# A change to a kernel

A Trainium2 kernel in raw Bass. Each change is traced through the code before it is run; then its result is given, and at the end why.

## The inputs

From the reference program:

~~~python
kernel_name = 'mk_flamingo_gated_d2_seqx_r8_99fe43'
~~~

The reference program's inputs, by name, type and shape:

~~~text
x: float32 [4, 512, 128]
ctx_1024: float32 [4, 77, 128]
g_xattn: float32 [2]
g_ffn: float32 [2]
L0_xattn_Wq: float32 [128, 128]
L0_xattn_bq: float32 [128]
L0_xattn_Wkv: float32 [128, 256]
L0_xattn_bkv: float32 [256]
L0_xattn_Wp: float32 [128, 128]
L0_xattn_bp: float32 [128]
L0_ffn_router_W: float32 [128, 8]
L0_ffn_router_b: float32 [8]
L0_ffn_ln_g: float32 [8, 128]
L0_ffn_ln_b: float32 [8, 128]
L0_ffn_W1: float32 [8, 128, 512]
L0_ffn_b1: float32 [8, 512]
L0_ffn_W2: float32 [8, 512, 128]
L0_ffn_b2: float32 [8, 128]
L1_xattn_wq: float32 [128, 128]
L1_xattn_bq: float32 [128]
L1_xattn_wk: float32 [128, 128]
L1_xattn_bk: float32 [128]
L1_xattn_wv: float32 [128, 128]
L1_xattn_bv: float32 [128]
L1_xattn_wo: float32 [128, 128]
L1_xattn_bo: float32 [128]
L1_ffn_gate_w: float32 [8, 128]
L1_ffn_correction_bias: float32 [8]
L1_ffn_Wg: float32 [8, 128, 64]
L1_ffn_Wu: float32 [8, 128, 64]
L1_ffn_Wd: float32 [8, 64, 128]
L1_ffn_Wg_s: float32 [128, 64]
L1_ffn_Wu_s: float32 [128, 64]
L1_ffn_Wd_s: float32 [64, 128]
~~~

## The kernel

This version passes the check below. Parts that the changes do not touch are left out, as marked.

~~~python
import concourse.bass as bass
from concourse import mybir
from contextlib import ExitStack
F32 = mybir.dt.float32
F32R = mybir.dt.float32r
I32 = mybir.dt.int32
ALU = mybir.AluOpType
ACT = mybir.ActivationFunctionType
AX = mybir.AxisListType
HP = 64
P = 128
B = 4
T = 4
Q = T * P
L = 2
S = 77
HD = 8
G = 4
HG = 4
H = G * HG
GW = HG * HD
KG = HG * S
C = -(-KG // P)
E = 8
FF = 512
FC = FF // P
I1 = 64
PAIRS = E // 2
EPS = 1e-5
SCALE = 1.0 / float(HD) ** 0.5
ROUTED_SCALE = 2.5
RSQRT_GUESS = 0x5F3759DF
N = B * Q
R = N + P
NT = (2 * N + E * (P - 1)) // P
W1_AT, W2_AT, B1_AT, B2_AT = 0, FF, 2 * FF, 2 * FF + FC
WW = B2_AT + P
R_BK, R_BQ, R_BV, R_B1, R_LNG, R_LNB, R_GW = 0, 8, 16, 18, 50, 58, 66
ROWS = 74
CH = [(c * P) % S for c in range(C)]
def build(nc, I, out):
    ctx = ExitStack()
    with ctx:
        def sb(name, shape, dt=F32):
            return ctx.enter_context(nc.sbuf_tensor(name, shape, dt))
        def sem(name):
            return ctx.enter_context(nc.semaphore(name))
        X = sb("X", [P, B * T, P])
# ... lines 49 to 84 left out
        Z = sb("Z", [P, 2, G, Q], F32R)
# ... lines 86 to 113 left out
        before = sb("before", [P, T + 1, E])
# ... lines 115 to 156 left out
        ps = ctx.enter_context(nc.psum_tensor("ps", [P, 8, 512], F32))
        S0, O, D, F, RB = 0, 2, 3, 4, 7
        KB = (O, D, F + 2, RB)
        K1 = 3 * GW + H
        QB = (F, F + 2, F + 1, F)
        G3, U3, C3, Y3 = 0, F, F + 2, O
        TX, HB, YB = 0, 2, 4
        xs_dram = nc.dram_tensor("expert_rows", [(E + 1) * R, P], F32).ap()
        y_dram = nc.dram_tensor("expert_out", [NT * P, P], F32).ap()
# ... lines 166 to 198 left out
        LN = L * B
        block = ctx.enter_context(nc.Block())
        def tails(eng, experts, done):
            eng.wait_ge(table_sb, 1)
            for e in experts:
                row = eng.value_load(tailI[0:1, e:e + 1], min_val=0, max_val=E * R)
                eng.dma_start(xs_dram[bass.ds(row, P), :], zero[:, :]).then_inc(done, 16)
        @block.sync
        def _(sp):
            def load_x(b):
                sp.dma_start(X[:, T * b:T * (b + 1), :],
                             I["x"][b].rearrange("(t p) d -> p t d", p=P)).then_inc(x_in[b], 16)
# ... lines 211 to 236 left out
            def load_tile(i, ring):
                row = sp.value_load(offsetI[0:1, bass.ds(i, 1)], min_val=0, max_val=E * R)
                sp.dma_start(xg[:, ring, :], xs_dram[bass.ds(row, P), :]).then_inc(xg_in[ring], 16)
# ... lines 240 to 245 left out
            def store_tile(i, ring):
                sp.wait_ge(yo_sb, i + 1)
                sp.dma_start(y_dram[bass.ds(i * P, P), :], yo[:, ring, :]).then_inc(y_st[ring], 16)
# ... lines 249 to 268 left out
        def _(pool):
            n = [0]
            def link(ins):
                n[0] += 1
                ins.then_inc(pstep, 1)
                pool.wait_ge(pstep, n[0])
# ... lines 275 to 321 left out
            def keys(s):
                l, b = divmod(s, B)
                pool.wait_ge(k_sb, G * (l + 1))
                if s >= 2:
                    pool.wait_ge(s_ps, G * C * (s - 1))
                for g in range(G):
                    o = K4[:, s % 2, g, 0:KG].rearrange("p (h k) -> p h k", h=HG)
                    k = kst[:, l, g, S * b:S * (b + 1)]
                    pool.tensor_tensor(o, k.unsqueeze(1).broadcast_to([P, HG, S]),
                                       maskK[:, g, :].unsqueeze(2).broadcast_to([P, HG, S]),
                                       ALU.mult).then_inc(k4_ready, 1)
                pool.wait_ge(k4_ready, G * (s + 1))
            def add_bias(s):
                l, b = divmod(s, B)
                pool.wait_ge(bpx_sb, l + 1)
                pool.wait_ge(xn_ready, s + 1)
                xb = X[:, T * b:T * (b + 1), :]
                pool.tensor_tensor(xb, xb, bpx[:, l, :].unsqueeze(1).broadcast_to([P, T, P]), ALU.add).then_inc(bias_sb, 1)
                pool.wait_ge(bias_sb, s + 1)
            def q_lower(s, g):
                pool.wait_ge(qh_sb, G * s + g + 1)
                z = Z[GW:2 * GW, s % 2, g, :]
                pool.tensor_tensor(z, qf[GW:2 * GW, g, :], z.bitcast(F32), ALU.subtract).then_inc(z_sb, 1)
                pool.wait_ge(z_sb, G * s + g + 1)
            def scatter(b):
                for t in range(T):
                    if t == 0:
                        pool.wait_ge(row_sb, b + 1)
                    for k in range(2):
                        pool.indirect_dma_start(
                            out=xs_dram, in_=xh[:, b % 2, t, :], in_offset=None,
                            out_offset=bass.IndirectOffsetOnAxis(ap=rowI[:, k, b, t:t + 1], axis=0),
                        ).then_inc(scattered[b], 16)
                pool.wait_ge(scattered[b], 16 * 2 * T)
# ... lines 356 to 379 left out
            def gather(b):
                for t in range(T):
                    for k, dst in enumerate((y1, y2)):
                        pool.indirect_dma_start(
                            out=dst[:, T * b + t, :], in_=y_dram, out_offset=None,
                            in_offset=bass.IndirectOffsetOnAxis(ap=getI[:, k, T * b + t:T * b + t + 1], axis=0),
                        ).then_inc(gathered[b], 16)
                pool.wait_ge(gathered[b], 16 * 2 * T)
# ... lines 388 to 394 left out
            for s in range(B, 2 * B - 1):
                for g in range(G):
                    q_lower(s + 1, g)
                if s == B:
                    gather(3)
                else:
                    add_bias(s + 1)
                if s + 2 < 2 * B:
                    keys(s + 2)
        @block.scalar
        def _(eng):
# ... lines 406 to 432 left out
            def key_rows(l):
                for g in range(G):
                    eng.wait_ge(k_ps, G * l + g + 1)
                    bias = cols[:, R_BK + G * l + g:R_BK + G * l + g + 1]
                    eng.activation(kst[:, l, g, :], ps[:, KB[g], 0:B * S], ACT.Identity, bias=bias)
                    third = slice(2 * GW, 3 * GW)
                    eng.activation(khi[third, g, :], ps[third, KB[g], 0:B * S], ACT.Identity,
                                   bias=bias[third]).then_inc(kh_sb, 1)
            key_rows(0)
            def x_copy(s):
                eng.wait_ge(xt_ps, s + 1)
                eng.activation(xT[:, :], ps[:, F, :], ACT.Copy).then_inc(xt_sb, 1)
            def q_upper(s, g):
                l = s // B
                eng.wait_ge(q_ps, G * s + g + 1)
                if s >= 2:
                    eng.wait_ge(s_ps, G * C * (s - 1))
                if s >= 1:
                    eng.wait_ge(z_sb, G * (s - 1) + g + 1)
                bias = cols[:, R_BQ + G * l + g:R_BQ + G * l + g + 1]
                eng.activation(Z[0:3 * GW, s % 2, g, :], ps[0:3 * GW, QB[g], :], ACT.Identity, bias=bias[0:3 * GW])
                eng.activation(qf[GW:2 * GW, g, :], ps[GW:2 * GW, QB[g], :], ACT.Identity,
                               bias=bias[GW:2 * GW]).then_inc(qh_sb, 1)
            def m_rows(s):
                eng.wait_ge(mt_ps, s + 1)
                if s >= 2:
                    eng.wait_ge(s_ps, G * C * (s - 1))
                eng.activation(Z[3 * GW:3 * GW + H, s % 2, :, :],
                               ps[3 * GW:3 * GW + H, F, :].unsqueeze(1).broadcast_to([H, G, Q]),
                               ACT.Copy).then_inc(mz_sb, 1)
            def exps(s, c, g):
                i = G * C * s + G * c + g
                n = C * s + c
                eng.wait_ge(s_ps, i + 1)
                if n >= 2 and g == 0:
                    eng.wait_ge(pv_done, n - 1)
                eng.activation(Pr[:, n % 2, g, :], ps[:, S0 + i % 2, :], ACT.Exp, scale=SCALE).then_inc(p_sb, 1)
            def route_copy(b):
                eng.wait_ge(xa_ps, b + 1)
                eng.activation(xaT[:, :], ps[:, RB, :], ACT.Copy).then_inc(xa_sb, 1)
            def route_exp(b):
                eng.wait_ge(dif_sb, b + 1)
                eng.activation(e2[:, :], t4[:, :], ACT.Exp).then_inc(e2_sb, 1)
            def scale_w1(s):
                eng.wait_ge(b1_ps, s + 1)
                for e in (2 * s, 2 * s + 1):
                    w = w12[:, e, W1_AT:W1_AT + FF]
                    eng.activation(w, w, ACT.Copy, scale=cols[:, R_LNG + e:R_LNG + e + 1]).then_inc(w1_scaled, 1)
            def mix_copy(b):
                eng.wait_ge(t3_ps, b + 1)
                eng.activation(x3T[:, b, :], ps[:, RB, :], ACT.Copy).then_inc(t3_sb, 1)
            def mix_exp(b):
                eng.wait_ge(l3_sb, b + 1)
                eng.activation(ex[:, :, :], lw[:, :, :], ACT.Exp).then_inc(e3_sb, 1)
            def mix_gates(b):
                eng.wait_ge(c3_ps, b + 1)
                at = b % 2 * HP
                eng.activation(cwT[at:at + E, b // 2, :], ps[at:at + E, RB, :], ACT.Copy).then_inc(c3h_sb, 1)
            def mix_silu(i):
                eng.wait_ge(g_ps, i + 1)
                if i >= 2:
                    eng.wait_ge(su_sb, i - 1)
                eng.activation(sg[:, i % 2, :], ps[:, G3 + i % 2, :], ACT.Silu).then_inc(sg_sb, 1)
            def attention(l):
                s0 = l * B
                x_copy(s0)
                for g in range(G):
                    q_upper(s0, g)
                m_rows(s0)
                for s in range(s0, s0 + B):
                    more, prev = s + 1 < s0 + B, s > s0
                    p = s - s0 - 1
                    for i in range(G * C):
                        exps(s, i // G, i % G)
                        if more and i == 1:
                            x_copy(s + 1)
                        if more and i == 3:
                            q_upper(s + 1, 0)
                            q_upper(s + 1, 1)
                        if prev and i == 7:
                            (route_copy if l == 0 else mix_copy)(p)
                        if more and i == 7:
                            q_upper(s + 1, 2)
                            q_upper(s + 1, 3)
                        if l == 1 and prev and i == 7:
                            mix_exp(p)
                    if more:
                        m_rows(s + 1)
                    if l == 0:
                        if prev:
                            route_exp(p)
                        scale_w1(s)
                    elif prev:
                        mix_gates(p)
            attention(0)
            route_copy(B - 1)
            route_exp(B - 1)
            tails(eng, range(1, E, 2), tails_act)
            key_rows(1)
            def gelu(i, par, ring):
                eng.wait_ge(h_ps, i + 1)
                if not isinstance(i, int) or i >= 2:
                    eng.wait_ge(y_ps, i - 1)
                for c in range(FC):
                    ins = eng.activation(hid[:, par, c, :], ps[:, HB + par, P * c:P * (c + 1)], ACT.Gelu,
                                         bias=wcur[:, ring, B1_AT + c:B1_AT + c + 1])
                ins.then_inc(a_sb, 1)
            gelu(0, 0, 0)
            with eng.Fori(0, (NT - 3) // 4) as k:
                for u in range(1, 5):
                    gelu(k * 4 + u, u % 2, u % 4)
            gelu(NT - 2, (NT - 2) % 2, (NT - 2) % 4)
            gelu(NT - 1, (NT - 1) % 2, (NT - 1) % 4)
            attention(1)
            PA = PAIRS + 1
            for i in range(2):
                mix_silu(i)
            mix_copy(B - 1)
            mix_exp(B - 1)
            for i in range(2, PA):
                mix_silu(i)
            mix_gates(B - 1)
            for i in range(PA, B * PA):
                mix_silu(i)
        @block.tensor
        def _(pe):
            def mm(o, w, x, start=True, stop=True):
                return nc.tensor.matmul(o, w, x, start=start, stop=stop)
            pe.wait_ge(pstep, 2)
            pe.wait_ge(rows_in, 16 * 12)
            nc.tensor.transpose(ps[:, F, 0:ROWS], rows[:, :], ident[0:ROWS, 0:ROWS]).then_inc(cols_ps, 1)
            pe.wait_ge(ctx_in, 16)
            for b in range(B):
                ins = nc.tensor.transpose(ps[:, F + 1, S * b:S * (b + 1)], ctx_sb[:, b, :], ident[0:S, 0:S])
            ins.then_inc(ctx_ps, 1)
            def key_products(l):
                pe.wait_ge(prep_sb, l + 1)
                for g in range(G):
                    mm(ps[:, KB[g], 0:B * S], wkS[:, l, g, :], ctxT[:, :, 0, :]).then_inc(k_ps, 1)
                mm(ps[:, S0, 0:P], bvb[:, l, :], wp[:, l, :]).then_inc(bv_ps, 1)
                pe.wait_ge(kh_sb, G * (l + 1))
                pe.wait_ge(bpx_sb, l + 1)
            key_products(0)
            def front_x(s):
                pe.wait_ge(xn_ready, s + 1)
                if s % B:
                    pe.wait_ge(mz_sb, s)
                for t in range(T):
                    ins = nc.tensor.transpose(ps[:, F, P * t:P * (t + 1)], xn[:, T * (s % B) + t, :], ident[:, :])
                ins.then_inc(xt_ps, 1)
            def front_v(s):
                l, b = divmod(s, B)
                pe.wait_ge(wv_sb, l + 1)
                rep = ctxT[:, b, :, :].rearrange("p r k -> p (r k)")
                for c in range(C):
                    ins = mm(ps[:, F + 1, P * c:P * (c + 1)], rep[:, CH[c]:CH[c] + P], wv[:, l, :])
                ins.then_inc(v_ps, 1)
            def front_q(s, g):
                l = s // B
                if g == 0:
                    pe.wait_ge(xt_sb, s + 1)
                if g == 1 and 2 <= s < B:
                    pe.wait_ge(b1_sb, s - 1)
                if g == 2:
                    pe.wait_ge(v_sb, s + 1)
                if g == 3:
                    pe.wait_ge(qh_sb, G * s + 1)
                mm(ps[:, QB[g], :], wqS[:, l, g, :], xT[:, :]).then_inc(q_ps, 1)
            def front_mx(s, t):
                for g in range(G):
                    j = G * t + g
                    if t == 0:
                        pe.wait_ge(k4_ready, G * s + g + 1)
                    if t == 0:
                        pe.wait_ge(z_sb, G * s + g + 1)
                    if j < 3:
                        pe.wait_ge(qh_sb, G * (s + 1))
                    else:
                        pe.wait_ge(mx_done, T * G * s + j - 2)
                    mm(ps[:, F + j % 3, 0:KG], Z[0:3 * GW, s % 2, g, P * t:P * (t + 1)],
                       K4[0:3 * GW, s % 2, g, 0:KG]).then_inc(mx_ps, 1)
            def front_m(s):
                pe.wait_ge(mx_done, T * G * (s + 1))
                for t in range(T):
                    ins = mm(ps[:, F, P * t:P * (t + 1)], mpad[:, t, :], ident[:, :])
                ins.then_inc(mt_ps, 1)
            def scores(s, c, g):
                i = G * C * s + G * c + g
                if c == 0 and g == 0:
                    pe.wait_ge(mz_sb, s + 1)
                if i >= 2:
                    pe.wait_ge(p_sb, i - 1)
                mm(ps[:, S0 + i % 2, :], K4[0:K1, s % 2, g, P * c:P * (c + 1)],
                   Z[0:K1, s % 2, g, :]).then_inc(s_ps, 1)
            def pv(s, c):
                n = C * s + c
                pe.wait_ge(p_sb, G * (n + 1))
                if c == 0:
                    pe.wait_ge(v_sb, s + 1)
                    if s:
                        pe.wait_ge(res_done, s)
                for bank, w in ((O, V4[:, s % 2, c, :]), (D, maskV[:, c, :])):
                    for g in range(G):
                        cols_g = slice(GW * g, GW * (g + 1))
                        ins = nc.tensor.matmul(ps[cols_g, bank, :], w[:, cols_g], Pr[:, n % 2, g, :],
                                               start=c == 0, stop=c == C - 1, tile_position=(0, GW * g))
                ins.then_inc(pv_done, 1)
            def w1_bias(s):
                pe.wait_ge(mx_done, T * G * min(s + 2, B))
                pe.wait_ge(w1_in, 16 * E)
                for e in (2 * s, 2 * s + 1):
                    for c in range(FC):
                        i = FC * (e % 2) + c
                        ins = mm(ps[:, F + 2, i:i + 1], w12[:, e, W1_AT + P * c:W1_AT + P * (c + 1)], cols[:, R_LNB + e:R_LNB + e + 1])
                ins.then_inc(b1_ps, 1)
            def project(s):
                pe.wait_ge(ot_sb, s + 1)
                for t in range(T):
                    ins = mm(ps[:, D, P * t:P * (t + 1)], oT[:, P * t:P * (t + 1)], wpx[:, s // B, :])
                ins.then_inc(proj_ps, 1)
            def transposed(bank, src, done):
                for t in range(T):
                    ins = nc.tensor.transpose(ps[:, bank, P * t:P * (t + 1)], src(t), ident[:, :])
                ins.then_inc(done, 1)
            def route_x(b):
                pe.wait_ge(xa_ready, b + 1)
                if b:
                    pe.wait_ge(row_sb, b)
                transposed(RB, lambda t: xa[:, t, :], xa_ps)
            def route_logits(b):
                pe.wait_ge(xa_sb, b + 1)
                for t in range(T):
                    ins = mm(ps[:, RB, E * t:E * (t + 1)], xaT[:, P * t:P * (t + 1)], rw[:, :])
                ins.then_inc(lg_ps, 1)
            def route_places(b):
                pe.wait_ge(both_sb, b + 1)
                mm(ps[:, RB, 0:T * E], earlier[:, :], both[:, :, :].rearrange("p t e -> p (t e)"), True, False)
                mm(ps[:, RB, 0:T * E], ones[:, :], before[:, 0:T, :].rearrange("p t e -> p (t e)"),
                   False, True).then_inc(place_ps, 1)
            def mix_x(b):
                pe.wait_ge(n3_ready, b + 1)
                if b:
                    pe.wait_ge(c3l_sb, b)
                else:
                    pe.wait_ge(get_sb, 1)
                transposed(RB, lambda t: xn[:, T * b + t, :], t3_ps)
            def mix_logits(b):
                pe.wait_ge(t3_sb, b + 1)
                for t in range(T):
                    ins = mm(ps[:, RB, E * t:E * (t + 1)], x3T[:, b, P * t:P * (t + 1)], cols[:, R_GW:R_GW + E])
                ins.then_inc(l3_ps, 1)
            def mix_gates(b):
                pe.wait_ge(c3_sb, b + 1)
                transposed(RB, lambda t: gpad[:, t, :], c3_ps)
            def mix_pair(i):
                b, a = divmod(i, PAIRS + 1)
                if i >= 2:
                    pe.wait_ge(sg_sb, i - 1)
                mm(ps[:, G3 + i % 2, :], wg1[:, a, :], x3T[:, b, :]).then_inc(g_ps, 1)
                if i >= 2:
                    pe.wait_ge(su_sb, i - 1)
                mm(ps[:, U3 + i % 2, :], wu1[:, a, :], x3T[:, b, :]).then_inc(u_ps, 1)
                if a < PAIRS:
                    if a == 0:
                        pe.wait_ge(c3l_sb, b + 1)
                    if i:
                        pe.wait_ge(h3_sb, i)
                    half = slice(b % 2 * HP, b % 2 * HP + HP)
                    mm(ps[:, C3, :], pickr[half, a, :], cwT[half, b // 2, :]).then_inc(c_ps, 1)
            def mix_out(b):
                pe.wait_ge(h3_sb, (b + 1) * (PAIRS + 1))
                if b >= 2:
                    pe.wait_ge(x_out, b - 1)
                for t in range(T):
                    for a in range(PAIRS + 1):
                        ins = mm(ps[:, Y3 + b % 2, P * t:P * (t + 1)], hT[:, b % 2 * (PAIRS + 1) + a, P * t:P * (t + 1)],
                                 wd1[:, a, :], a == 0, a == PAIRS)
                ins.then_inc(y3_ps, 1)
            def attention(l):
                s0 = l * B
                front_x(s0)
                front_v(s0)
                for g in range(G):
                    front_q(s0, g)
                for t in range(T):
                    front_mx(s0, t)
                front_m(s0)
                for s in range(s0, s0 + B):
                    n, more, prev = s + 1, s + 1 < s0 + B, s > s0
                    p = s - s0 - 1
                    scores(s, 0, 0)
                    scores(s, 0, 1)
                    if more:
                        front_x(n)
                    scores(s, 0, 2)
                    scores(s, 0, 3)
                    if more:
                        front_v(n)
                        front_q(n, 0)
                    if prev:
                        project(s - 1)
                    if more:
                        front_q(n, 1)
                    scores(s, 1, 0)
                    scores(s, 1, 1)
                    pv(s, 0)
                    scores(s, 1, 2)
                    scores(s, 1, 3)
                    if prev:
                        (route_x if l == 0 else mix_x)(p)
                    if more:
                        front_q(n, 2)
                        front_q(n, 3)
                    if prev:
                        (route_logits if l == 0 else mix_logits)(p)
                    if more:
                        front_mx(n, 0)
                    scores(s, 2, 0)
                    if more:
                        front_mx(n, 1)
                    scores(s, 2, 1)
                    pv(s, 1)
                    if more:
                        front_mx(n, 2)
                    scores(s, 2, 2)
                    if more:
                        front_mx(n, 3)
                    scores(s, 2, 3)
                    if more:
                        front_m(n)
                    pv(s, 2)
                    if prev:
                        (route_places if l == 0 else mix_gates)(p)
                    if l == 0:
                        w1_bias(s)
                project(s)
            attention(0)
            route_x(B - 1)
            route_logits(B - 1)
            route_places(B - 1)
            pe.wait_ge(row_sb, B)
            mm(ps[:, RB, 0:E], ones[:, :], before[:, T, :]).then_inc(count_ps, 1)
            pe.wait_ge(attw1_in, 16 * 4)
            pe.wait_ge(res_done, B)
            for i in range(4):
                ins = nc.tensor.transpose(ps[:, F + 1, P * i:P * (i + 1)], wnat[:, i, :], ident[:, :])
            ins.then_inc(wt_ps, 1)
            key_products(1)
            def tile_x(i, par, ring, turn):
                pe.wait_ge(xg_in[ring], (turn + 1) * 16)
                if not isinstance(i, int) or i >= 2:
                    pe.wait_ge(xg_sb, i - 1)
                nc.tensor.transpose(ps[:, TX + par, 0:P], xg[:, ring, :], ident[:, :]).then_inc(t_ps, 1)
            def tile_hidden(i, par, ring):
                pe.wait_ge(xg_sb, i + 1)
                pe.wait_ge(wc_sb, i + 1)
                if not isinstance(i, int) or i >= 2:
                    pe.wait_ge(a_sb, i - 1)
                for c in range(FC):
                    ins = mm(ps[:, HB + par, P * c:P * (c + 1)], wcur[:, ring, W1_AT + P * c:W1_AT + P * (c + 1)],
                             xgT[:, par, :])
                ins.then_inc(h_ps, 1)
            def tile_out(i, par, ring):
                pe.wait_ge(a_sb, i + 1)
                if not isinstance(i, int) or i >= 2:
                    pe.wait_ge(yo_sb, i - 1)
                for c in range(FC):
                    ins = mm(ps[:, YB + par, 0:P], hid[:, par, c, :],
                             wcur[:, ring, W2_AT + P * c:W2_AT + P * (c + 1)], c == 0, c == FC - 1)
                ins.then_inc(y_ps, 1)
            tile_x(0, 0, 0, 0)
            tile_x(1, 1, 1, 0)
            tile_hidden(0, 0, 0)
            for u in range(1, 5):
                tile_x(u + 1, (u + 1) % 2, (u + 1) % 4, (u + 1) // 4)
                tile_hidden(u, u % 2, u % 4)
                tile_out(u - 1, (u - 1) % 2, (u - 1) % 4)
            with pe.Fori(1, (NT - 3) // 4) as k:
                for u in range(1, 5):
                    tile_x(k * 4 + (u + 1), (u + 1) % 2, (u + 1) % 4, k + (u + 1) // 4)
                    tile_hidden(k * 4 + u, u % 2, u % 4)
                    tile_out(k * 4 + (u - 1), (u - 1) % 2, (u - 1) % 4)
            i = NT - 2
            tile_x(i + 1, (i + 1) % 2, (i + 1) % 4, (i + 1) // 4)
            tile_hidden(i, i % 2, i % 4)
            tile_out(i - 1, (i - 1) % 2, (i - 1) % 4)
            i = NT - 1
            tile_hidden(i, i % 2, i % 4)
            tile_out(i - 1, (i - 1) % 2, (i - 1) % 4)
            tile_out(i, i % 2, i % 4)
            pe.wait_ge(yo_sb, NT)
            attention(1)
            PA = PAIRS + 1
            pe.wait_ge(m1w_in, M1W)
            pe.wait_ge(p_sb, G * C * LN)
            pe.wait_ge(res_done, LN)
            mix_pair(0)
            mix_pair(1)
            mix_x(B - 1)
            mix_logits(B - 1)
            for i in range(2, PA):
                mix_pair(i)
            mix_gates(B - 1)
            for b in range(1, B):
                for i in range(b * PA, (b + 1) * PA):
                    mix_pair(i)
                    if i == b * PA:
                        mix_out(b - 1)
            mix_out(B - 1)
        @block.vector
        def _(dve):
            n = [0]
            def link(ins):
                n[0] += 1
                ins.then_inc(dstep, 1)
                dve.wait_ge(dstep, n[0])
            def rsqrt(m):
                v, y, t = ve[:, 0:m], rs[:, 0:m], rt[:, 0:m]
                link(dve.tensor_scalar(y.bitcast(I32), v.bitcast(I32), -0.5, float(RSQRT_GUESS),
                                       ALU.mult, ALU.add))
                for _ in range(3):
                    link(dve.scalar_tensor_tensor(out=t, in0=y, scalar=-0.5, in1=y, op0=ALU.mult, op1=ALU.mult))
                    link(dve.tensor_tensor(t, t, v, ALU.mult))
                    link(dve.scalar_tensor_tensor(out=y, in0=t, scalar=1.5, in1=y, op0=ALU.add, op1=ALU.mult))
            def moments(m, src):
                for t in range(m):
                    ins = dve.bn_stats(st6w[:, t, :], src(t))
                link(ins)
                for t in range(m):
                    ins = dve.bn_aggr(mv[:, t, :], st6w[:, t, :])
                link(ins)
                link(dve.tensor_scalar(ve[:, 0:m], mv[:, 0:m, 1], EPS, None, ALU.add))
            def scaled(m, dst, src, at=0):
                for t in range(m):
                    ins = dve.tensor_scalar(dst(t), src(t), mv[:, t, 0:1], rs[:, at + t:at + t + 1], ALU.subtract, ALU.mult)
                return ins
            def norm(m, dst, src):
                moments(m, src)
                rsqrt(m)
                return scaled(m, dst, src)
            def ranks(x, m, into):
                k = [P, T, m, m]
                a, c = cmpa[:, 0:T * m * m], cmpb[:, 0:T * m * m]
                shaped = a.rearrange("p (t i j) -> p t i j", t=T, i=m)
                link(dve.tensor_tensor(shaped, x.unsqueeze(2).broadcast_to(k), x.unsqueeze(3).broadcast_to(k), ALU.subtract))
                link(dve.scalar_tensor_tensor(out=c, in0=a, scalar=0.0, in1=tri[m][:, :, :, :].rearrange("p t i j -> p (t i j)"),
                                              op0=ALU.is_ge, op1=ALU.mult))
                link(dve.scalar_tensor_tensor(out=a, in0=a, scalar=0.0, in1=c, op0=ALU.is_gt, op1=ALU.max))
                link(dve.tensor_reduce(into, shaped, AX.X, ALU.add))
            dve.memset(wkS[:, :, :, 3 * GW:P], 0.0)
            dve.memset(wqS[:, :, :, 3 * GW:P], 0.0)
            link(dve.memset(K4[:, :, :, KG:C * P].bitcast(F32), 0.0))
            dve.wait_ge(x_in[0], 16)
            norm(T, lambda t: xn[:, t, :], lambda t: X[:, t, :]).then_inc(xn_ready, 1)
            for b in range(1, B):
                dve.wait_ge(x_in[b], 16)
            norm(3 * T, lambda t: xn[:, T + t, :], lambda t: X[:, T + t, :]).then_inc(xn_ready, 3)
            dve.wait_ge(cols_ps, 1)
            link(dve.tensor_copy(cols[:, :], ps[:, F, 0:ROWS]))
# ... lines 892 to 896 left out
            def stack(l, wk, wq):
                for dst, src in ((wkS, wk), (wqS, wq)):
                    for g in range(G):
                        dve.tensor_copy(dst[:, l, g, 0:3 * GW].rearrange("p (r h d) -> p r h d", r=3, h=HG),
                                        src(g).unsqueeze(1).broadcast_to([P, 3, HG, HD]))
                return dve.tensor_copy(bvb[:, l, :], cols[:, R_BV + l:R_BV + l + 1].broadcast_to([P, P]))
            def lower_keys(l):
                for g in range(G):
                    dve.wait_ge(kh_sb, G * l + g + 1)
                    k = kst[2 * GW:3 * GW, l, g, :]
                    dve.tensor_tensor(k, k, khi[2 * GW:3 * GW, g, :].bitcast(F32), ALU.subtract).then_inc(k_sb, 1)
                dve.wait_ge(tg_sb, 1)
                dve.tensor_scalar(wpx[:, l, :], wp[:, l, :], tg[:, l:l + 1], None, ALU.mult)
                dve.wait_ge(bv_ps, l + 1)
                link(dve.tensor_tensor(bpb[:, l, :], ps[:, S0, 0:P], bpb[:, l, :], ALU.add))
                dve.tensor_scalar(bpx[:, l, :], bpb[:, l, :], tg[:, l:l + 1], None, ALU.mult).then_inc(bpx_sb, 1)
# ... lines 913 to 916 left out
            dve.wait_ge(consts, 1)
            def v_mask(s):
                dve.wait_ge(v_ps, s + 1)
                if s >= 2:
                    dve.wait_ge(pv_done, C * (s - 1))
                dve.tensor_tensor(V4[:, s % 2, :, :], ps[:, F + 1, 0:C * P].rearrange("p (c n) -> p c n", c=C),
                                  maskV[:, :, :], ALU.mult).then_inc(v_sb, 1)
            def maxima(s, t):
                for g in range(G):
                    j = G * t + g
                    dve.wait_ge(mx_ps, T * G * s + j + 1)
                    at = 3 * GW + HG * g
                    dve.tensor_reduce(mpad[:, t, at:at + HG], ps[:, F + j % 3, 0:KG].rearrange("p (h k) -> p h k", h=HG),
                                      AX.X, ALU.max).then_inc(mx_done, 1)
            def normalise(s):
                dve.wait_ge(pv_done, C * (s + 1))
                link(dve.reciprocal(rden[:, :], ps[:, D, :]))
                if s:
                    dve.wait_ge(proj_ps, s)
                dve.tensor_tensor(oT[:, :], ps[:, O, :], rden[:, :], ALU.mult).then_inc(ot_sb, 1)
            def residual(s):
                l, b = divmod(s, B)
                xb = X[:, T * b:T * (b + 1), :]
                dve.wait_ge(proj_ps, s + 1)
                dve.wait_ge(bias_sb, s + 1)
                ins = dve.tensor_tensor(xb, xb, ps[:, D, :].rearrange("p (t n) -> p t n", t=T), ALU.add)
                ins.then_inc(res_done, 1)
            def b1_copy(s):
                dve.wait_ge(b1_ps, s + 1)
                j = R_B1 + 2 * FC * s
                dve.tensor_tensor(w12[:, 2 * s:2 * s + 2, B1_AT:B1_AT + FC],
                                  ps[:, F + 2, 0:2 * FC].rearrange("p (e c) -> p e c", e=2),
                                  cols[:, j:j + 2 * FC].rearrange("p (e c) -> p e c", e=2), ALU.add).then_inc(b1_sb, 1)
            def route_norms(b):
                dve.wait_ge(res_done, b + 1)
                if b >= 2:
                    dve.wait_ge(scattered[b - 2], 16 * 2 * T)
                moments(T, lambda t: X[:, T * b + t, :])
                link(dve.scalar_tensor_tensor(out=ve[:, T:2 * T], in0=ve[:, 0:T], scalar=EPS, in1=mv[:, 0:T, 1],
                                              op0=ALU.mult, op1=ALU.add))
                rsqrt(2 * T)
                scaled(T, lambda t: xa[:, t, :], lambda t: X[:, T * b + t, :]).then_inc(xa_ready, 1)
                link(scaled(T, lambda t: xh[:, b % 2, t, :], lambda t: X[:, T * b + t, :], T))
                xb = X[:, T * b:T * (b + 1), :]
                link(dve.scalar_tensor_tensor(out=xb, in0=xa[:, :, :], scalar=tg[:, 2:3], in1=xb,
                                              op0=ALU.mult, op1=ALU.add))
            def route_choice(b):
                dve.wait_ge(lg_ps, b + 1)
                link(dve.tensor_tensor(lg[:, :, :], ps[:, RB, 0:T * E].rearrange("p (t e) -> p t e", t=T),
                                       rb[:, :].unsqueeze(1).broadcast_to([P, T, E]), ALU.add))
                dve.tensor_reduce(l1[:, :], lg[:, :, :], AX.X, ALU.max)
                ranks(lg[:, :, :], E, rank[:, :, :])
                dve.tensor_scalar(both[:, :, :], rank[:, :, :], 2.0, None, ALU.is_lt)
                dve.tensor_scalar(first[:, b, :, :], rank[:, :, :], 0.0, None, ALU.is_equal)
                link(dve.tensor_scalar(second[:, b, :, :], rank[:, :, :], 1.0, None, ALU.is_equal))
                dve.wait_ge(e2_sb, b) if b else None
                link(dve.tensor_tensor(lw[:, :, :], second[:, b, :, :], lg[:, :, :], ALU.mult))
                link(dve.tensor_reduce(t4[:, :], lw[:, :, :], AX.X, ALU.add))
                dve.tensor_tensor(t4[:, :], t4[:, :], l1[:, :], ALU.subtract).then_inc(dif_sb, 1)
                if b:
                    link(dve.tensor_copy(before[:, 0, :], before[:, T, :]))
                for t in range(T):
                    ins = dve.tensor_tensor(before[:, t + 1, :], before[:, t, :], both[:, t, :], ALU.add)
                    if t + 1 < T:
                        link(ins)
                ins.then_inc(both_sb, 1)
            def route_rows(b):
                dve.wait_ge(place_ps, b + 1)
                link(dve.tensor_tensor(place[:, b, :, :], ps[:, RB, 0:T * E].rearrange("p (t e) -> p t e", t=T),
                                       region[:, :].unsqueeze(1).broadcast_to([P, T, E]), ALU.add))
                dve.tensor_tensor(lw[:, :, :], first[:, b, :, :], place[:, b, :, :], ALU.mult)
                link(dve.tensor_tensor(ex[:, :, :], second[:, b, :, :], place[:, b, :, :], ALU.mult))
                dve.tensor_reduce(rowF[:, 0, :], lw[:, :, :], AX.X, ALU.add)
                link(dve.tensor_reduce(rowF[:, 1, :], ex[:, :, :], AX.X, ALU.add))
                dve.tensor_copy(rowI[:, :, b, :], rowF[:, :, :]).then_inc(row_sb, 1)
                dve.wait_ge(e2_sb, b + 1)
                link(dve.tensor_scalar(l1[:, :], e2[:, :], 1.0, None, ALU.add))
                link(dve.reciprocal(l1[:, :], l1[:, :]))
                link(dve.tensor_scalar(w_first[:, b, :], l1[:, :], tg[:, 2:3], None, ALU.mult))
                link(dve.tensor_tensor(w_second[:, b, :], w_first[:, b, :], e2[:, :], ALU.mult))
            def mix_norm(b):
                dve.wait_ge(res_done, B + b + 1)
                norm(T, lambda t: xn[:, T * b + t, :], lambda t: X[:, T * b + t, :]).then_inc(n3_ready, 1)
            def mix_logits(b):
                dve.wait_ge(l3_ps, b + 1)
                dve.tensor_scalar(lw[:, :, :], ps[:, RB, 0:T * E].rearrange("p (t e) -> p t e", t=T),
                                  -1.0, 88.0, ALU.mult, ALU.min).then_inc(l3_sb, 1)
            def mix_choice(b):
                dve.wait_ge(e3_sb, b + 1)
                link(dve.tensor_scalar(ex[:, :, :], ex[:, :, :], 1.0, None, ALU.add))
                link(dve.reciprocal(ex[:, :, :], ex[:, :, :]))
                link(dve.tensor_tensor(lg[:, :, :], ex[:, :, :], cb[:, :].unsqueeze(1).broadcast_to([P, T, E]), ALU.add))
                two = lg[:, :, :].rearrange("p t (g e) -> p t g e", e=2)
                link(dve.tensor_tensor(gsc[:, :, :], two[:, :, :, 0], two[:, :, :, 1], ALU.add))
                ranks(gsc[:, :, :], E // 2, rank[:, :, 0:E // 2])
                link(dve.tensor_scalar(gsc[:, :, :], rank[:, :, 0:E // 2], 2.0, None, ALU.is_lt))
                link(dve.tensor_tensor(two, two, gsc[:, :, :].unsqueeze(3).broadcast_to([P, T, E // 2, 2]), ALU.mult))
                ranks(lg[:, :, :], E, rank[:, :, :])
                link(dve.tensor_scalar(rank[:, :, :], rank[:, :, :], 4.0, None, ALU.is_lt))
                link(dve.tensor_tensor(ex[:, :, :], ex[:, :, :], rank[:, :, :], ALU.mult))
                link(dve.tensor_reduce(t4[:, :], ex[:, :, :], AX.X, ALU.add))
                link(dve.tensor_scalar(t4[:, :], t4[:, :], 1e-20, None, ALU.add))
                link(dve.reciprocal(t4[:, :], t4[:, :]))
                link(dve.tensor_scalar(t4[:, :], t4[:, :], ROUTED_SCALE, None, ALU.mult))
                at = b % 2 * HP
                dve.tensor_tensor(gpad[:, :, at:at + E], ex[:, :, :], t4[:, :].unsqueeze(2).broadcast_to([P, T, E]),
                                  ALU.mult).then_inc(c3_sb, 1)
            def mix_gates(b):
                dve.wait_ge(c3h_sb, b + 1)
                at = b % 2 * HP
                dve.tensor_tensor(cwT[at + 32:at + 32 + E, b // 2, :], ps[at:at + E, RB, :],
                                  cwT[at:at + E, b // 2, :].bitcast(F32),
                                  ALU.subtract).then_inc(c3l_sb, 1)
            def mix_pair(i):
                b, a = divmod(i, PAIRS + 1)
                h = hT[:, b % 2 * (PAIRS + 1) + a, :]
                dve.wait_ge(sg_sb, i + 1)
                dve.wait_ge(u_ps, i + 1)
                if b >= 2:
                    dve.wait_ge(y3_ps, b - 1)
                dve.tensor_tensor(h, sg[:, i % 2, :], ps[:, U3 + i % 2, :], ALU.mult).then_inc(su_sb, 1)
                dve.wait_ge(su_sb, i + 1)
                if a < PAIRS:
                    dve.wait_ge(c_ps, b * PAIRS + a + 1)
                    dve.tensor_tensor(h, h, ps[:, C3, :], ALU.mult).then_inc(h3_sb, 1)
                else:
                    dve.tensor_copy(rt[:, 0:1], rs[:, 0:1]).then_inc(h3_sb, 1)
            def mix_residual(b):
                dve.wait_ge(y3_ps, b + 1)
                xb = X[:, T * b:T * (b + 1), :]
                dve.scalar_tensor_tensor(out=xb, in0=ps[:, Y3 + b % 2, :].rearrange("p (t n) -> p t n", t=T),
                                         scalar=tg[:, 3:4], in1=xb, op0=ALU.mult, op1=ALU.add).then_inc(x_out, 1)
            def combine(b):
                dve.wait_ge(gathered[b], 16 * 2 * T)
                for y, w in ((y1, w_first), (y2, w_second)):
                    for t in range(T):
                        x = X[:, T * b + t, :]
                        ins = dve.scalar_tensor_tensor(out=x, in0=y[:, T * b + t, :], scalar=w[:, b, t:t + 1], in1=x,
                                                       op0=ALU.mult, op1=ALU.add)
                    if y is y1:
                        link(ins)
                ins.then_inc(combined, 1)
                dve.wait_ge(combined, b + 1)
                norm(T, lambda t: xn[:, T * b + t, :], lambda t: X[:, T * b + t, :]).then_inc(xn_ready, 1)
            def attention(l):
                s0 = l * B
                v_mask(s0)
                for t in range(T):
                    maxima(s0, t)
                if l == 1:
                    combine(1)
                v_mask(s0 + 1)
                for s in range(s0, s0 + B):
                    n, more, prev = s + 1, s + 1 < s0 + B, s > s0
                    p = s - s0 - 1
                    if l == 1 and prev:
                        mix_logits(p)
                    if more:
                        for t in range(T):
                            maxima(n, t)
                    if prev:
                        (route_choice if l == 0 else mix_choice)(p)
                    normalise(s)
                    if prev:
                        (route_rows if l == 0 else mix_gates)(p)
                    if l == 1 and s + 2 < s0 + B:
                        combine(s + 2 - s0)
                    if s + 2 < s0 + B:
                        v_mask(s + 2)
                    if l == 0:
                        b1_copy(s)
                    residual(s)
                    (route_norms if l == 0 else mix_norm)(s - s0)
            attention(0)
            route_choice(B - 1)
            route_rows(B - 1)
            dve.wait_ge(count_ps, 1)
            link(dve.tensor_copy(count[:, :], ps[:, RB, 0:E]))
            dve.tensor_tensor(tailI[:, :], count[:, :], region[:, :], ALU.add)
            link(dve.tensor_scalar(tilesI[:, :], count[:, :], 1.0 / P, (P - 1) / P - 0.498, ALU.mult, ALU.add))
            link(dve.tensor_copy(tiles[:, :], tilesI[:, :]))
            link(dve.tensor_tensor(sumtri[:, :, :], tri[E][:, 0, :, :], tiles[:, :].unsqueeze(1).broadcast_to([P, E, E]), ALU.mult))
            link(dve.tensor_reduce(begin[:, :], sumtri[:, :, :], AX.X, ALU.add))
            link(dve.tensor_tensor(end[:, :], begin[:, :], tiles[:, :], ALU.add))
            k = [P, NT, E]
            link(dve.tensor_tensor(past[:, :, :], end[:, :].unsqueeze(1).broadcast_to(k),
                                   tileno[:, :].unsqueeze(2).broadcast_to(k), ALU.is_le))
            link(dve.tensor_reduce(eT[:, :], past[:, :, :], AX.X, ALU.add))
            link(dve.tensor_tensor(past[:, :, :], past[:, :, :], tiles[:, :].unsqueeze(1).broadcast_to(k), ALU.mult))
            link(dve.tensor_reduce(sT[:, :], past[:, :, :], AX.X, ALU.add))
            link(dve.tensor_tensor(sT[:, :], tileno[:, :], sT[:, :], ALU.subtract))
            link(dve.tensor_scalar(sT[:, :], sT[:, :], float(P), None, ALU.mult))
            link(dve.scalar_tensor_tensor(out=sT[:, :], in0=eT[:, :], scalar=float(R), in1=sT[:, :], op0=ALU.mult, op1=ALU.add))
            dve.tensor_scalar(expertI[:, :], eT[:, :], float(E - 1), None, ALU.min)
            dve.tensor_scalar(offsetI[:, :], sT[:, :], float(E * R), None, ALU.min).then_inc(table_sb, 1)
            dve.wait_ge(table_sb, 1)
            def weights(i, ring):
                if not isinstance(i, int) or i >= 4:
                    dve.wait_ge(yo_sb, i - 3)
                e = dve.value_load(expertI[0:1, bass.ds(i, 1)], min_val=0, max_val=E - 1)
                dve.tensor_copy(wcur[:, ring, :], w12[:, bass.ds(e, 1), :].rearrange("p o w -> p (o w)")).then_inc(wc_sb, 1)
            def tile_x(i, par):
                dve.wait_ge(t_ps, i + 1)
                if not isinstance(i, int) or i >= 2:
                    dve.wait_ge(h_ps, i - 1)
                dve.tensor_copy(xgT[:, par, :], ps[:, TX + par, 0:P]).then_inc(xg_sb, 1)
            def tile_out(i, par, ring, turn):
                dve.wait_ge(y_ps, i + 1)
                if not isinstance(turn, int) or turn > 0:
                    dve.wait_ge(y_st[ring], turn * 16)
                dve.tensor_tensor(yo[:, ring, :], ps[:, YB + par, 0:P], wcur[:, ring, B2_AT:B2_AT + P],
                                  ALU.add).then_inc(yo_sb, 1)
            dve.wait_ge(w1_scaled, E)
            dve.wait_ge(b1_sb, B)
            dve.wait_ge(w2_in, 16 * E)
            dve.wait_ge(b2_in, 16)
            for i in range(3):
                weights(i, i)
            dve.wait_ge(wt_ps, 1)
            link(dve.tensor_copy(wT[:, :, :], ps[:, F + 1, :].rearrange("p (i n) -> p i n", i=4)))
            dve.tensor_copy(wp[:, 1, :], wT[:, 3, :])
            cols_of = lambda i: lambda g: wT[:, i, GW * g:GW * (g + 1)].rearrange("p (h d) -> p h d", h=HG)
            stack(1, cols_of(1), cols_of(0)).then_inc(prep_sb, 1)
            dve.tensor_copy(wv[:, 1, :], wT[:, 2, :]).then_inc(wv_sb, 1)
            lower_keys(1)
            tile_x(0, 0)
            tile_x(1, 1)
            link(dve.scalar_tensor_tensor(out=begin[:, :], in0=begin[:, :], scalar=float(P), in1=region[:, :],
                                          op0=ALU.mult, op1=ALU.subtract))
            k = [P, B * T, E]
            flat = lambda a: a[:, :, :, :].rearrange("p b t e -> p (b t) e")
            link(dve.tensor_tensor(flat(place), flat(place), begin[:, :].unsqueeze(1).broadcast_to(k), ALU.add))
            link(dve.tensor_tensor(flat(wide), flat(first), flat(place), ALU.mult))
            link(dve.tensor_reduce(getF[:, 0, :], flat(wide), AX.X, ALU.add))
            link(dve.tensor_tensor(flat(wide), flat(second), flat(place), ALU.mult))
            link(dve.tensor_reduce(getF[:, 1, :], flat(wide), AX.X, ALU.add))
            dve.tensor_copy(getI[:, :, :], getF[:, :, :]).then_inc(get_sb, 1)
            with dve.Fori(0, (NT - 3) // 4) as k:
                for u in range(1, 5):
                    weights(k * 4 + (u + 2), (u + 2) % 4)
                    tile_x(k * 4 + (u + 1), (u + 1) % 2)
                    tile_out(k * 4 + (u - 1), (u - 1) % 2, (u - 1) % 4, k + (u - 1) // 4)
            i = NT - 2
            tile_x(i + 1, (i + 1) % 2)
            for i in range(NT - 3, NT):
                tile_out(i, i % 2, i % 4, i // 4)
            dve.wait_ge(yo_sb, NT)
            combine(0)
            attention(1)
            PA = PAIRS + 1
            mix_pair(0)
            mix_logits(B - 1)
            mix_pair(1)
            for i in range(2, PA):
                mix_pair(i)
            mix_choice(B - 1)
            mix_pair(PA)
            mix_gates(B - 1)
            mix_residual(0)
            for i in range(PA + 1, B * PA):
                mix_pair(i)
                if i % PA == 0:
                    mix_residual(i // PA - 1)
            mix_residual(B - 1)
_INS = ["x", "ctx_1024", "g_xattn", "g_ffn", "L0_xattn_Wq", "L0_xattn_bq", "L0_xattn_Wkv", "L0_xattn_bkv",
        "L0_xattn_Wp", "L0_xattn_bp", "L0_ffn_router_W", "L0_ffn_router_b", "L0_ffn_ln_g", "L0_ffn_ln_b",
        "L0_ffn_W1", "L0_ffn_b1", "L0_ffn_W2", "L0_ffn_b2", "L1_xattn_wq", "L1_xattn_bq", "L1_xattn_wk",
        "L1_xattn_bk", "L1_xattn_wv", "L1_xattn_bv", "L1_xattn_wo", "L1_xattn_bo", "L1_ffn_gate_w",
        "L1_ffn_correction_bias", "L1_ffn_Wg", "L1_ffn_Wu", "L1_ffn_Wd", "L1_ffn_Wg_s", "L1_ffn_Wu_s",
        "L1_ffn_Wd_s"]
def kernel(**inputs):
    import numpy as np
    import concourse.bacc as bacc
    from concourse.bass_utils import run_bass_kernel_spmd
    nc = bacc.Bacc("TRN2", target_bir_lowering=False, num_devices=1)
    arrays, aps = {}, {}
    for name in _INS:
        a = np.ascontiguousarray(inputs[name])
        arrays[f"in_{name}"] = a
        aps[name] = nc.dram_tensor(f"in_{name}", a.shape, mybir.dt.from_np(a.dtype), kind="ExternalInput").ap()
    out = nc.dram_tensor("out", inputs["x"].shape, F32, kind="ExternalOutput").ap()
    build(nc, aps, out)
    r = run_bass_kernel_spmd(nc, [arrays], core_ids=[0])
    return r.results[0]["out"]
~~~

## The check

Each version is built for the chip and then run in the instruction-level simulator with its race detector on. The run must end, and the outputs must be finite and agree with the reference within bounds. A version can fail by a data race, a semaphore race, a deadlock, NaN or inf, wrong values, a read of memory that it has not written, or a refusal by the build. The simulator fills memory that was never written with NaN and refuses most reads of bytes that still belong to an earlier tile.

## Change 1, to the kernel above

~~~diff
--- before.py
+++ after.py
@@ -509,13 +509,13 @@
                         if more and i == 3:
                             q_upper(s + 1, 0)
                             q_upper(s + 1, 1)
-                        if prev and i == 7:
-                            (route_copy if l == 0 else mix_copy)(p)
                         if more and i == 7:
                             q_upper(s + 1, 2)
                             q_upper(s + 1, 3)
-                        if l == 1 and prev and i == 7:
-                            mix_exp(p)
+                        if l == 1 and s >= s0 + 2 and i == 7:
+                            mix_gates(s - s0 - 2)
+                        if prev and i == 8:
+                            (route_copy if l == 0 else mix_copy)(p)
                     if more:
                         m_rows(s + 1)
                     if l == 0:
@@ -523,7 +523,7 @@
                             route_exp(p)
                         scale_w1(s)
                     elif prev:
-                        mix_gates(p)
+                        mix_exp(p)
             attention(0)
             route_copy(B - 1)
             route_exp(B - 1)
@@ -547,6 +547,7 @@
             PA = PAIRS + 1
             for i in range(2):
                 mix_silu(i)
+            mix_gates(B - 2)
             mix_copy(B - 1)
             mix_exp(B - 1)
             for i in range(2, PA):
@@ -736,17 +737,16 @@
                     scores(s, 1, 0)
                     scores(s, 1, 1)
                     pv(s, 0)
+                    if l == 1 and s >= s0 + 2:
+                        mix_gates(s - s0 - 2)
                     scores(s, 1, 2)
                     scores(s, 1, 3)
-                    if prev:
-                        (route_x if l == 0 else mix_x)(p)
                     if more:
                         front_q(n, 2)
                         front_q(n, 3)
+                        front_mx(n, 0)
                     if prev:
-                        (route_logits if l == 0 else mix_logits)(p)
-                    if more:
-                        front_mx(n, 0)
+                        (route_x if l == 0 else mix_x)(p)
                     scores(s, 2, 0)
                     if more:
                         front_mx(n, 1)
@@ -754,6 +754,8 @@
                     pv(s, 1)
                     if more:
                         front_mx(n, 2)
+                    if prev:
+                        (route_logits if l == 0 else mix_logits)(p)
                     scores(s, 2, 2)
                     if more:
                         front_mx(n, 3)
@@ -761,8 +763,8 @@
                     if more:
                         front_m(n)
                     pv(s, 2)
-                    if prev:
-                        (route_places if l == 0 else mix_gates)(p)
+                    if l == 0 and prev:
+                        route_places(p)
                     if l == 0:
                         w1_bias(s)
                 project(s)
@@ -828,6 +830,7 @@
             pe.wait_ge(res_done, LN)
             mix_pair(0)
             mix_pair(1)
+            mix_gates(B - 2)
             mix_x(B - 1)
             mix_logits(B - 1)
             for i in range(2, PA):
@@ -1069,24 +1072,35 @@
                 for s in range(s0, s0 + B):
                     n, more, prev = s + 1, s + 1 < s0 + B, s > s0
                     p = s - s0 - 1
-                    if l == 1 and prev:
-                        mix_logits(p)
                     if more:
-                        for t in range(T):
+                        maxima(n, 0)
+                    if l == 1 and s >= s0 + 2:
+                        mix_gates(s - s0 - 2)
+                    if more:
+                        for t in range(1, T):
                             maxima(n, t)
-                    if prev:
-                        (route_choice if l == 0 else mix_choice)(p)
-                    normalise(s)
-                    if prev:
-                        (route_rows if l == 0 else mix_gates)(p)
-                    if l == 1 and s + 2 < s0 + B:
-                        combine(s + 2 - s0)
-                    if s + 2 < s0 + B:
-                        v_mask(s + 2)
                     if l == 0:
+                        if prev:
+                            route_choice(p)
+                        normalise(s)
+                        if prev:
+                            route_rows(p)
+                        if s + 2 < s0 + B:
+                            v_mask(s + 2)
                         b1_copy(s)
-                    residual(s)
-                    (route_norms if l == 0 else mix_norm)(s - s0)
+                        residual(s)
+                        route_norms(s)
+                    else:
+                        if prev:
+                            mix_logits(p)
+                        normalise(s)
+                        if s + 2 < s0 + B:
+                            combine(s + 2 - s0)
+                            v_mask(s + 2)
+                        residual(s)
+                        if prev:
+                            mix_choice(p)
+                        mix_norm(s - s0)
             attention(0)
             route_choice(B - 1)
             route_rows(B - 1)
@@ -1165,6 +1179,7 @@
             attention(1)
             PA = PAIRS + 1
             mix_pair(0)
+            mix_gates(B - 2)
             mix_logits(B - 1)
             mix_pair(1)
             for i in range(2, PA):
~~~

### Trace

1. The diff, hunk by hunk.
   - ACT `attention`: `route_copy`/`mix_copy(p)` go from i == 7 to i == 8. `mix_exp(p)` goes to the end of s. `mix_gates` runs one step late, as `mix_gates(s-s0-2)` at i == 7. Touches RB (bank 7), xaT, x3T, ex, lw, cwT.
   - ACT tail: `mix_gates(B - 2)` after two silus.
   - PE `attention`: late `mix_gates` after `pv(s, 0)`; `front_mx(n, 0)` now precedes `route_x`/`mix_x`; the logits follow `front_mx(n, 2)`; `route_places` stays for l == 0 only.
   - PE tail: `mix_gates(B - 2)` between `mix_pair(1)` and `mix_x(B - 1)`.
   - DVE `attention`: `maxima(n, 0)`, late `mix_gates`, maxima 1..3. For l == 1 then `mix_logits(p)`, `normalise`, `combine`, `v_mask`, `residual`, `mix_choice(p)`, `mix_norm`.
   - DVE tail: `mix_gates(B - 2)` after `mix_pair(0)`.

2. Layer 0, s = 1, n = 2, p = 0. Can PE and ACT block each other? PE `front_mx(2, 0)` needs k4_ready, z_sb 9..12 and qh_sb 12. ACT gives qh_sb 12 at i = 7, before exps 8. For j = 3, PE waits mx_done >= 33, given by the first of DVE's `maxima(2, 0)`. Then `route_x(0)` waits xa_ready 1, which `route_norms(0)` gave in the previous DVE trip. PE issues scores(2,0), ACT runs exps 8 and then `route_copy(0)` on xa_ps 1. PE `route_logits(0)` waits xa_sb 1. In between, PE needs p_sb through exps 7 for scores(2,1) and `pv(1, 1)`, which ACT finishes before `route_copy`. No cycle.

3. DVE reads all maxima before `route_choice`, while `route_logits` now sits between `front_mx(n, 2)` and `front_mx(n, 3)`. It waits only for ACT, so DVE's last maxima arrive. DVE's layer 0 order is otherwise the old one. Bank RB: logits overwrite after xa_sb; places after both_sb, which follows the DVE read of logits; the next `route_x` waits row_sb. Each reader is covered before the next write. At s = 3 there are no maxima, and `route_x(2)` waits xa_ready 3 and row_sb 2, both from earlier trips.

4. Pool code for layer 0 is partly left out. Could it tie `q_lower(n)` to something now later on PE? Apart from the one on its own DMAs' `scattered[b]`, the printed wait of `scatter` is row_sb, which comes from `route_rows`, behind all maxima of n in both versions; a scatter of p before `q_lower(n)` would have stopped the old order too. The rest of that loop is not judged.

5. Layer 1, s = 5, p = 0. PE: `front_mx(6, 0)`, `mix_x(0)` on n3_ready 1 and get_sb, scores, `front_mx(6, 1)`, `pv(5, 1)`, `front_mx(6, 2)`, `mix_logits(0)` on t3_sb 1. ACT gives t3_sb after exps 8. DVE after maxima: `mix_logits(0)` gives l3_sb 1. ACT: `m_rows(6)`, then `mix_exp(0)`. DVE goes on to `normalise(5)`, `combine(3)` and `v_mask(7)`.
   `v_mask(7)` waits v_ps 8, issued by PE at s = 6. That needs scores at s = 6, so ACT must have left s = 5; `mix_exp(0)` waits only l3_sb 1, already sent. `front_x(7)` waits xn_ready 8, sent by `combine(3)`. This closes.

6. `residual(5)` then waits proj_ps 6, from `project(5)` at PE s = 6, before `pv(6, 0)`. `mix_choice(0)` waits e3_sb 1 and gives c3_sb 1. PE reaches `pv(6, 0)`, which waits res_done 6, then `mix_gates(0)` on c3_sb 1. The residual precedes the choice on DVE, so neither wait turns back on PE.

7. Late gates at s = 6. DVE: `maxima(7, 0)`, then `mix_gates(0)` on c3h_sb 1. ACT sends it at i = 7 after `q_upper(7, 3)`, needing c3_ps 1. PE issued those transposes before scores(1,2), so exps 7 does not depend on the copy. PE then issues `front_mx(7, 0)`; its j = 3 wait needs one reduction from `maxima(7, 0)`, which is exactly what was placed before DVE's `mix_gates`. Next `mix_x(1)` waits c3l_sb 1, which DVE sends once c3h_sb arrives. ACT's exps 8 waits for scores behind `mix_x(1)`, but ACT has already passed `mix_gates(0)`. At s = 7 DVE skips maxima and the same chain runs with values 2.

8. Bank RB in layer 1: `mix_x` output is read by ACT and closed by t3_sb; logits read by DVE, then l3_sb, e3_sb, c3_sb before PE `mix_gates`; the gates are read by ACT, then by DVE behind c3h_sb, and `mix_x(b)` waits `c3l_sb, b`. The collision rule in the Trainium skill's "PSUM — Partial Sum Buffer" concerns different engines in one bank and quadrant. Those waits separate ACT, DVE and PE. The open accumulation of `pv` is in banks 2 and 3, so transposes into bank 7 cannot clear its bits.

9. SBUF reuse. gpad: PE reads all its columns for b, while `mix_choice(b + 1)` writes the other half. DVE `mix_gates(b)` waits c3h_sb, behind c3_ps, and precedes that choice. ex: ACT `mix_exp(1)` writes over what `mix_choice(0)` read; ACT passed c3_ps 1, behind c3_sb 1, at i = 7. lw: DVE `mix_logits(1)` follows the e3_sb 1 wait in `mix_choice(0)`. cwT: b selects distinct half and index pairs, and DVE's lower part goes to at+32. The scratch ve, rs, rt, mv is used only by DVE's norms, joined by `link`. xn of batch b is rewritten by `mix_norm` after its front transposes fed the whole step, as before.

10. Tail. PE `mix_pair(0)` needs c3l_sb 1, `mix_pair(1)` needs h3_sb 1. DVE `mix_pair(0)` needs sg_sb 1, u_ps 1, c_ps 1: all available. PE `mix_gates(2)` needs c3_sb 3, from DVE s = 7. ACT copies after silu 1, whose g_ps 2 precedes it on PE. DVE `mix_gates(2)` gives c3l_sb 3, so `mix_x(3)` runs; then t3_sb 4, l3_ps 4, l3_sb 4, e3_sb 4. PE `mix_pair(2)` waits h3_sb 2, given by DVE `mix_pair(1)`. `mix_choice(3)` follows pair 4 and feeds PE `mix_gates(3)`. DVE `mix_pair(5)` needs ACT silu 5, behind ACT `mix_gates(3)`, which needs only PE's c3_ps 4. For it PE waits c3l_sb 2, already met.

11. Increment counts: c3_ps, c3h_sb and c3l_sb each get batches 0, 1 in the loop and 2, 3 in the tail, in order and once; t3, l3 and e3 likewise. No new operand shape, bank or allocation appears.

12. Weighing: no printed line leads to a fault. The riskiest new access is the delayed gates transpose in RB beside `mix_x` of the next batch; `pe.wait_ge(c3l_sb, b)` closes it, and `maxima(n, 0)` ahead of DVE `mix_gates` keeps it from locking. The forecast is a pass, with the unseen Pool lines as the remaining doubt.

Verdict before the run: it passes the check (chance of passing: 91 in 100).

### Result

The version passed the check.

## Why change 1 passed

A near version deadlocked:

~~~text
DeadlockException: Deadlock detected!
simulate(): machine quiescent with 9 timeline(s) still parked — deadlock:
  Core 0: PE waits for DVE, DVE waits for PE.
  The program has branches, so an instruction said to be still to come may never run.
  Core 0: PE is stuck at I-2565 (EventSemaphore, just before kernel.py:582): xn_ready (Sem130) is 6 and must be >= 7. DVE I-4356 (TensorScalarPtr, kernel.py:870) would add 1, but comes 57 instructions after I-4268, where DVE is stuck; 1 more instruction would add to it.
[cut]
~~~

From that version to this one:

~~~diff
--- before.py
+++ after.py
@@ -1074,5 +1074,9 @@
                     p = s - s0 - 1
                     if more:
-                        for t in range(T):
+                        maxima(n, 0)
+                    if l == 1 and s >= s0 + 2:
+                        mix_gates(s - s0 - 2)
+                    if more:
+                        for t in range(1, T):
                             maxima(n, t)
                     if l == 0:
@@ -1088,17 +1092,14 @@
                         route_norms(s)
                     else:
-                        if s >= s0 + 2:
-                            mix_gates(s - s0 - 2)
                         if prev:
                             mix_logits(p)
                         normalise(s)
                         if s + 2 < s0 + B:
+                            combine(s + 2 - s0)
                             v_mask(s + 2)
+                        residual(s)
                         if prev:
                             mix_choice(p)
-                        residual(s)
                         mix_norm(s - s0)
-                        if s + 2 < s0 + B:
-                            combine(s + 2 - s0)
             attention(0)
             route_choice(B - 1)
~~~

The place most easily broken is the order of `combine` and `v_mask` in layer 1 on the vector queue. `v_mask(s + 2)` waits `v_ps`, which comes from `front_v(n)` one step later. PE issues that after `front_x(n)`, which waits `xn_ready`, and `combine(s + 2 - s0)` sends that increment. Here `combine(s + 2 - s0)` stands directly before `v_mask(s + 2)`.

The near version had `combine` after `mix_norm`. Its message shows PE with `xn_ready` at 6, needing 7. That is `front_x(6)` at s = 5: the first norms give 4, and `combine(0)` and `combine(1)` make 6. `combine(2)` would give 7, but on DVE at s = 4 it lay behind `v_mask(6)`, which waits `v_ps` 7 from `front_v(6)`, queued behind `front_x(6)`. I-4268 is likely that wait; the message does not name it.

The rule comes from the code: a queue cannot send an increment placed behind its own wait for that increment's consumer.

The near version likely held a second cycle at s = 6 (not run). `mix_gates(0)` stood after all of `maxima(7, t)`, while PE's `front_mx(7, 1)` stood behind `mix_x(1)`, which waits `c3l_sb` 1. Placing `mix_gates` after `maxima(n, 0)` avoids it.

On a chip. No chip run of this version is shown, and a pass in the simulator leaves that open.

The trace in hindsight. The forecast was right. Step 5 decided it: `v_mask(7)` needs `v_ps` 8, `front_x(7)` needs `xn_ready` 8, and `combine(3)` sends it first. It ran s = 5; the near version stopped on the same chain one step earlier, needing `xn_ready` 7. Step 7 closed the other cycle, around `c3l_sb`.

Step 11 is false in "t3, l3 and e3 likewise": those get batches 0, 1 and 2 in the loop and only batch 3 in the tail; the total of four each holds. Step 9 is false where it says that `rs` and `rt` are used only by DVE's norms: the `else` branch of DVE `mix_pair` copies `rs[:, 0:1]` to `rt[:, 0:1]`. Step 12 named the RB access as riskiest, credited `maxima(n, 0)` with keeping it from locking, and left out the `combine` order.

Step 4 rested on left-out Pool lines; the pass settles that doubt for the simulator only.

To carry over. When blocks are reordered on one engine's queue, check for each wait moved ahead of an increment whether the awaited producer on the other queue sits behind a wait for that increment; trace it on the first trip where both exist.
